# A change to a kernel

A Trainium2 kernel in Tile for eight cores. Each change is traced through the code before it is run; then its result is given, and at the end why.

## The inputs

From the reference program:

~~~python
kernel_name = 'mk_xattn_ffn_d1_seqx_r4_3297f5'
~~~

The reference program's inputs, by name, type and shape, before any split over the cores:

~~~text
x: bfloat16 [32, 256, 256]
ctx_1024: bfloat16 [32, 77, 256]
L0_xattn_Wq: bfloat16 [256, 256]
L0_xattn_bq: bfloat16 [256]
L0_xattn_Wk: bfloat16 [256, 256]
L0_xattn_bk: bfloat16 [256]
L0_xattn_Wv: bfloat16 [256, 256]
L0_xattn_bv: bfloat16 [256]
L0_xattn_Wo: bfloat16 [256, 256]
L0_xattn_bo: bfloat16 [256]
L0_ffn_w1_w: bfloat16 [1024, 256]
L0_ffn_w1_s: bfloat16 [1024]
L0_ffn_w2_w: bfloat16 [1024, 256]
L0_ffn_w2_s: bfloat16 [1024]
L0_ffn_h1_w: bfloat16 [1024, 1024]
L0_ffn_h1_s: bfloat16 [1024]
L0_ffn_h2_w: bfloat16 [1024, 1024]
L0_ffn_h2_s: bfloat16 [1024]
L0_ffn_w3_w: bfloat16 [256, 1024]
L0_ffn_w3_s: bfloat16 [256]
~~~

## The kernel

This version passes the check below.

~~~python
from concourse import mybir
import concourse.bass as bass
AF = mybir.ActivationFunctionType
ALU = mybir.AluOpType
BF = mybir.dt.bfloat16
F32 = mybir.dt.float32
I32 = mybir.dt.int32
AX = mybir.AxisListType
ALL = ("core_a", "core_b", "hbm")
P = 128
NB = 4
CUT = 4
TK = 77
H = 8
NEG = -1.0e30
EPS = 1e-5
SCALE = 32.0 ** -0.5
def input_shard_spec():
    return {
        "x": (ALL, None, None),
        "ctx_1024": (ALL, None, None),
        "L0_ffn_w1_w": (ALL, None),
        "L0_ffn_w1_s": (ALL,),
        "L0_ffn_w2_w": (ALL, None),
        "L0_ffn_w2_s": (ALL,),
        "L0_ffn_h1_w": (ALL, None),
        "L0_ffn_h1_s": (ALL,),
        "L0_ffn_h2_w": (ALL, None),
        "L0_ffn_h2_s": (ALL,),
        "L0_ffn_w3_w": (None, ALL),
    }
def _run(g, n=None):
    while n is None or n > 0:
        if next(g, "end") == "end":
            return
        if n is not None:
            n -= 1
def kernel(tc, ins, outs):
    nc = tc.nc
    out = outs[0]
    x_in = ins["x"]
    ctx_in = ins["ctx_1024"]
    NT = 2 * NB
    with (
        tc.sbuf_pool(name="const", bufs=1) as cp,
        tc.sbuf_pool(name="work", bufs=2) as wp,
        tc.psum_pool(name="psf", bufs=4) as psf,
        tc.psum_pool(name="pss", bufs=2) as pss,
        tc.psum_pool(name="pst", bufs=2) as pst,
    ):
        ENG = mybir.EngineType
        order = tc.manual_schedule(engines={ENG.PE, ENG.Activation, ENG.DVE, ENG.Pool})
        order.__enter__()
        nc.scalar.preload_act_table_set("natural_log_exp_and_others")
        xs = cp.tile([P, NB, 2, 256], BF, name="xs")
        cx = cp.tile([TK, NB, 256], BF, name="cx")
        wn = {n: cp.tile([P, 2, 256], BF, name="n_" + n) for n in ("Wq", "Wk", "Wv", "Wo")}
        bias = cp.tile([P, 2, 2], BF, name="bias")
        bo = cp.tile([P, 256], BF, name="bo")
        bv = cp.tile([TK, 256], BF, name="bv")
        sc = cp.tile([P, 6], BF, name="sc")
        wnat = cp.tile([P, 2560], BF, name="wnat")
        w3nat = cp.tile([P, 2, P], BF, name="w3nat")
        offs = {"w1": (0, 256), "w2": (256, 256), "h1": (512, 1024), "h2": (1536, 1024)}
        wz = cp.tile([P, 512], BF, name="wz")
        nc.vector.memset(wz[:], 0.0)
        def warm(n, w=512):
            ps = psf.tile([P, 512], F32, name="pz", tag="f")
            for _ in range(n):
                nc.tensor.matmul(ps[:, 0:w], wz[:, 0:P], wz[:, 0:w], start=True, stop=True)
        blk = cp.tile([P, 4, TK], BF, name="blk")
        ident = cp.tile([P, P], BF, name="ident")
        nc.vector.memset(ident[:], 1.0)
        nc.vector.memset(blk[:], 1.0)
        nc.gpsimd.affine_select(out=ident[:], in_=ident[:], pattern=[[-1, P]], compare_op=ALU.is_equal,
                                fill=0.0, base=0, channel_multiplier=1)
        def ldw(e, n):
            e.dma_start(out=wn[n][:], in_=ins["L0_xattn_" + n].rearrange("(t p) d -> p t d", p=P))
        def ldf(e, n):
            o, w = offs[n]
            e.dma_start(out=wnat[:, o:o + w], in_=ins[f"L0_ffn_{n}_w"][:])
        def lds(e, n):
            i = list(offs).index(n)
            e.dma_start(out=sc[:, i:i + 1], in_=ins[f"L0_ffn_{n}_s"].rearrange("(p o) -> p o", o=1))
        nc.sync.dma_start(out=xs[:, 0], in_=x_in[0].rearrange("(t p) d -> p t d", p=P))
        ldw(nc.scalar, "Wk")
        nc.sync.dma_start(out=cx[:], in_=ctx_in.rearrange("b k d -> k b d"))
        ldw(nc.scalar, "Wq")
        ldf(nc.sync, "w1")
        ldf(nc.sync, "w2")
        lds(nc.sync, "w1")
        lds(nc.sync, "w2")
        ldf(nc.sync, "h1")
        ldw(nc.sync, "Wv")
        ldw(nc.sync, "Wo")
        ldf(nc.sync, "h2")
        nc.sync.dma_start(out=w3nat[:], in_=ins["L0_ffn_w3_w"].rearrange("(t p) i -> p t i", p=P))
        nc.sync.dma_start(out=sc[:, 4:6], in_=ins["L0_ffn_w3_s"].rearrange("(t p) -> p t", p=P))
        nc.sync.dma_start(out=xs[:, 1:NB], in_=x_in[1:NB].rearrange("b (t p) d -> p b t d", p=P))
        for i, n in enumerate(("bk", "bq")):
            nc.gpsimd.dma_start(out=bias[:, i], in_=ins["L0_xattn_" + n].rearrange("(t p) -> p t", p=P))
        lds(nc.gpsimd, "h1")
        lds(nc.gpsimd, "h2")
        nc.gpsimd.affine_select(out=blk[:], in_=blk[:], pattern=[[-32, 4], [0, TK]], compare_op=ALU.is_ge,
                                fill=0.0, base=0, channel_multiplier=1)
        nc.gpsimd.affine_select(out=blk[:], in_=blk[:], pattern=[[32, 4], [0, TK]], compare_op=ALU.is_ge,
                                fill=0.0, base=31, channel_multiplier=-1)
        nc.gpsimd.dma_start(out=bv[:], in_=ins["L0_xattn_bv"][:].partition_broadcast(TK))
        nc.gpsimd.dma_start(out=bo[:], in_=ins["L0_xattn_bo"][:].partition_broadcast(P))
        w12a = cp.tile([P, 8, 4, P], BF, name="w12a")
        h1a = cp.tile([P, 8, 8, P], BF, name="h1a")
        h2a = cp.tile([P, 8, 8, P], BF, name="h2a")
        w3a = cp.tile([P, 8, 256], BF, name="w3a")
        oall = cp.tile([P, NT, 8, 256], BF, name="oall")
        groups = [list(range(8))]
        NSEND = 5 + CUT
        coll_cm = tc.collective(replica_groups=groups, shared_outs=[w12a[:], h1a[:], h2a[:], w3a[:], oall[:]],
                                sems=4 + NSEND)
        coll = coll_cm.__enter__()
        kflat = cp.tile([P, NB, 8 * TK], BF, name="kblk")
        kblk = kflat[:].rearrange("p b (m j k) -> p b m j k", m=2, j=4)
        mask = cp.tile([P, 4, TK], BF, name="mask")
        nc.vector.memset(mask[:], 0.0)
        vext = cp.tile([TK, NB, H, 33], BF, name="vext")
        nc.vector.memset(vext[:, :, :, 32:33], 1.0)
        epst = cp.tile([P, 1], F32, name="epst")
        nc.vector.memset(epst[:], EPS)
        biasf = cp.tile([P, 2, 2], F32, name="biasf")
        def ln_rstd(srcs, act):
            return ln_fin(ln_stats(srcs), len(srcs), act)
        def ln_raw(src):
            st = wp.tile([P, 6], F32, name="st", bufs=4)
            nc.vector.bn_stats(out=st[:], in_=src)
            return st
        def ln_aggr(raws):
            mv = wp.tile([P, len(raws), 2], F32, name=f"mv{len(raws)}", bufs=4)
            for i, st in enumerate(raws):
                nc.vector.bn_aggr(out=mv[:, i], in_=st[:])
            return mv
        def ln_stats(srcs):
            return ln_aggr([ln_raw(s_) for s_ in srcs])
        def ln_fin(mv, n, act):
            y = wp.tile([P, n], I32, name=f"y{n}", bufs=4)
            yf = y[:].bitcast(F32)
            a = wp.tile([P, n], F32, name=f"a{n}", bufs=4)[:]
            if act:
                nc.scalar.activation(out=a, in_=mv[:, :, 1], func=AF.Ln, bias=epst[:])
                nc.scalar.activation(out=yf, in_=a, func=AF.Exp, scale=-0.5)
            else:
                e = nc.gpsimd
                v = wp.tile([P, n], F32, name=f"v{n}", bufs=4)[:]
                e.tensor_scalar(out=v, in0=mv[:, :, 1], scalar1=EPS, scalar2=None, op0=ALU.add)
                e.tensor_scalar(out=y[:], in0=v.bitcast(I32), scalar1=-0.5, scalar2=1597463007.0,
                                op0=ALU.mult, op1=ALU.add)
                for _ in range(2):
                    e.tensor_tensor(out=a, in0=yf, in1=yf, op=ALU.mult)
                    e.tensor_tensor(out=a, in0=a, in1=v, op=ALU.mult)
                    e.tensor_scalar(out=a, in0=a, scalar1=-0.5, scalar2=1.5, op0=ALU.mult, op1=ALU.add)
                    e.tensor_tensor(out=yf, in0=a, in1=yf, op=ALU.mult)
            return mv, yf
        def ln_apply(dst, src, mvy, i, e=None):
            mv, yf = mvy
            return (e or nc.vector).tensor_scalar(out=dst, in0=src, scalar1=mv[:, i, 0:1], scalar2=yf[:, i:i + 1],
                                    op0=ALU.subtract, op1=ALU.mult)
        def evac(e, dst, src):
            if e is nc.scalar:
                nc.scalar.copy(out=dst, in_=src)
            else:
                return nc.vector.tensor_copy(out=dst, in_=src)
        def transp2(dst, src, eng, early=True):
            ps = pst.tile([P, 2, P], BF, name="pT", tag="t") if early else pss.tile([P, 2, P], BF, name="pTs", tag="S")
            for k in range(2):
                nc.tensor.transpose(ps[:, k], src[:, k * P:(k + 1) * P], ident[:])
            return evac(eng, dst, ps[:])
        wT = {n: cp.tile([P, 2, 256], BF, name="t_" + n) for n in wn}
        wt_ps = {}
        def wtrans(n, ev=True):
            ps = psf.tile([P, 2, 256], BF, name="pWT", tag="f")
            for t in range(2):
                for k in range(2):
                    nc.tensor.transpose(ps[:, k, t * P:(t + 1) * P], wn[n][:, t, k * P:(k + 1) * P], ident[:])
            wt_ps[n] = ps
            if ev:
                wt_evac(n)
        def wt_evac(n):
            nc.scalar.copy(out=wT[n][:], in_=wt_ps[n][:])
        cT = cp.tile([P, 2, NB, TK], BF, name="cT")
        def ctx_T(b0, n):
            pc = psf.tile([P, 2, NB, 80], BF, name="pc", tag="f")
            for i in range(n):
                for k in range(2):
                    nc.tensor.transpose(pc[:, k, i, 0:TK], cx[:, b0 + i, k * P:(k + 1) * P], ident[0:TK, 0:TK])
            return pc
        def ctx_ev(pc, b0, n, eng):
            evac(eng, cT[:, :, b0:b0 + n], pc[:, :, 0:n, 0:TK])
        def kproj_mm(b0, n):
            pk = psf.tile([P, 2, n, TK], F32, name="pk", tag="f")
            for m in range(2):
                for k in range(2):
                    nc.tensor.matmul(pk[:, m], wT["Wk"][:, k, m * P:(m + 1) * P], cT[:, k, b0:b0 + n],
                                     start=k == 0, stop=k == 1)
            return pk
        def kproj_ev(pk, b0, b, m):
            nc.vector.scalar_tensor_tensor(
                out=kblk[:, b, m], in0=pk[:, m, b - b0].unsqueeze(1).to_broadcast([P, 4, TK]),
                scalar=biasf[:, 0, m:m + 1], in1=blk[:], op0=ALU.add, op1=ALU.mult)
        def vproj_mm(b):
            pv = psf.tile([TK, 256], F32, name="pv", tag="f")
            for k in range(2):
                nc.tensor.matmul(pv[:], cT[:, k, b], wT["Wv"][:, k], start=k == 0, stop=k == 1)
            return pv
        def vproj_ev(pv, b):
            nc.vector.tensor_tensor(
                out=vext[:, b, :, 0:32], in0=pv[:].rearrange("p (h d) -> p h d", d=32),
                in1=bv[:].rearrange("p (h d) -> p h d", d=32), op=ALU.add)
        def vproj(b):
            vproj_ev(vproj_mm(b), b)
        xb = cp.tile([P, NT, 256], F32, name="xb")
        x1s, xT1s = {}, {}
        def resid(e, ts):
            for t in ts:
                e.tensor_tensor(out=xb[:, t], in0=xs[:, t // 2, t % 2], in1=bo[:], op=ALU.add)
        def s_xhat(st, t, mvy, i, e=None):
            st["xh"] = wp.tile([P, 256], BF, name="xh", bufs=3)
            ln_apply(st["xh"][:], xs[:, t // 2, t % 2], mvy, i, e)
        def s_xT(st, t, eng=None):
            st["xT"] = wp.tile([P, 2, P], BF, name="xT", bufs=3)
            transp2(st["xT"][:], st["xh"], eng or nc.vector, t < 2)
        def s_q(st, t):
            pq = pst.tile([P, 2, P], F32, name="pq", tag="t") if t < 2 else pss.tile([P, 2, P], F32, name="pqs", tag="S")
            for m in range(2):
                for k in range(2):
                    nc.tensor.matmul(pq[:, m], wT["Wq"][:, k, m * P:(m + 1) * P], st["xT"][:, k],
                                     start=k == 0, stop=k == 1)
            st["qT"] = wp.tile([P, 2, P], BF, name="qT", bufs=3)
            nc.vector.tensor_tensor(out=st["qT"][:], in0=pq[:],
                                    in1=biasf[:, 1].unsqueeze(2).to_broadcast([P, 2, P]), op=ALU.add)
        def s_S(st, t, m):
            b = t // 2
            if m == 0:
                st["Sm"] = wp.tile([P, H, TK], BF, name="Sm", bufs=3)
                st["Pm"] = wp.tile([P, H, TK], BF, name="Pm", bufs=3)
            S = pss.tile([P, 4, TK], F32, name="S", tag="S")
            hs = slice(4 * m, 4 * m + 4)
            pe_mask = t == 0
            if pe_mask:
                nc.tensor.matmul(S[:], ident[:], mask[:], start=True, stop=False)
            nc.tensor.matmul(S[:], st["qT"][:, m], kflat[:, b, 4 * TK * m:4 * TK * (m + 1)], start=not pe_mask, stop=True)
            if t % 2 == 0 and not pe_mask:
                nc.vector.tensor_tensor(out=S[:], in0=S[:], in1=mask[:], op=ALU.add)
            st["S", m] = S
        def s_mx(st, m):
            st["mx", m] = wp.tile([P, 4, 1], F32, name="mx", bufs=4)
            nc.vector.tensor_reduce(out=st["mx", m][:, :, 0], in_=st["S", m][:], axis=AX.X, op=ALU.max)
        def s_sub(st, m):
            nc.vector.tensor_tensor(out=st["Sm"][:, 4 * m:4 * m + 4], in0=st["S", m][:],
                                    in1=st["mx", m][:].to_broadcast([P, 4, TK]), op=ALU.subtract)
        def s_exp(st, h0, h1):
            nc.scalar.activation(out=st["Pm"][:, h0:h1], in_=st["Sm"][:, h0:h1], func=AF.Exp, scale=SCALE)
        def s_PT(st, t, m, eng=None):
            if m == 0:
                st["PT"] = wp.tile([TK, H, P], BF, name="PT", bufs=3)
            hs = slice(4 * m, 4 * m + 4)
            pP = pst.tile([TK, 4, P], BF, name="pP", tag="t")
            for h in range(4):
                nc.tensor.transpose(pP[:, h], st["Pm"][:, 4 * m + h], ident[:])
            evac(eng or nc.vector, st["PT"][:, hs], pP[:])
        def s_PV(st, t):
            s_PV1(st, t)
            s_PV2(st)
        def s_PV1(st, t):
            pO = pst.tile([P, H, 33], F32, name="pO", tag="t")
            for h in range(H):
                nc.tensor.matmul(pO[:, h], st["PT"][:, h], vext[:, t // 2, h], start=True, stop=True)
            st["pO"] = pO
        def s_PV2(st):
            pO = st["pO"]
            rz = wp.tile([P, H, 1], F32, name="rz", bufs=3)
            nc.vector.reciprocal(out=rz[:], in_=pO[:, :, 32:33])
            st["O"] = wp.tile([P, H, 32], BF, name="O", bufs=3)
            nc.vector.tensor_tensor(out=st["O"][:], in0=pO[:, :, 0:32], in1=rz[:].to_broadcast([P, H, 32]), op=ALU.mult)
        def s_OT(st, t):
            st["OT"] = wp.tile([P, 2, P], BF, name="OT", bufs=3)
            transp2(st["OT"][:], st["O"][:].rearrange("p h d -> p (h d)"), nc.scalar)
        def s_Wo(st, t):
            py = pst.tile([P, 256], F32, name="py", tag="t")
            for k in range(2):
                nc.tensor.matmul(py[:], st["OT"][:, k], wT["Wo"][:, k], start=k == 0, stop=k == 1)
            st["py"] = py
        def s_x1(st, t):
            x1s[t] = wp.tile([P, 256], F32, name="x1", bufs=6)
            nc.vector.tensor_tensor(out=x1s[t][:], in0=st["py"][:], in1=xb[:, t], op=ALU.add)
        def s_x1hat(st, t, mvy, i):
            st["xh1"] = wp.tile([P, 256], BF, name="xh1", bufs=3)
            return ln_apply(st["xh1"][:], x1s[t][:], mvy, i)
        def ln_in(ts):
            return ln_fin(ln_stats([xs[:, t // 2, t % 2] for t in ts]), len(ts), False)
        sts = [{} for _ in range(NT)]
        cur = {}
        def f_in(ts, by_tanh=False):
            N = len(ts) * P
            G = 512 // N
            xT1 = xT1s[ts]
            hT = wp.tile([P, 8, N], BF, name="hT", tag="hg", bufs=6)
            cur[ts] = hT
            for mp in range(8 // G):
                p1 = psf.tile([P, G, N], F32, name="p1", tag="f")
                p2 = psf.tile([P, G, N], F32, name="p2", tag="f")
                th = wp.tile([P, G, N], BF, name="th", tag="th", bufs=3)
                cuts = [(0, G)] if mp < 8 // G - 1 else [(0, G // 2), (G // 2, G)]
                for pp, w0 in ((p1, 0), (p2, 2)):
                    for i in range(G):
                        for k in range(2):
                            nc.tensor.matmul(pp[:, i], w12a[:, G * mp + i, w0 + k], xT1[:, k], start=k == 0, stop=k == 1)
                    if w0 == 0:
                        for c0, c1 in cuts:
                            nc.scalar.activation(out=th[:, c0:c1], in_=p1[:, c0:c1], func=AF.Tanh if by_tanh else AF.Silu,
                                                 scale=0.5 if by_tanh else 1.0)
                        yield
                if by_tanh:
                    u = wp.tile([P, G, N], F32, name="u", tag="u", bufs=2)
                    nc.vector.scalar_tensor_tensor(out=u[:], in0=th[:], scalar=1.0, in1=p1[:], op0=ALU.add, op1=ALU.mult)
                    nc.vector.scalar_tensor_tensor(out=hT[:, G * mp:G * mp + G], in0=u[:], scalar=0.5, in1=p2[:],
                                                   op0=ALU.mult, op1=ALU.mult)
                else:
                    for c0, c1 in cuts:
                        nc.vector.tensor_tensor(out=hT[:, G * mp + c0:G * mp + c1], in0=th[:, c0:c1], in1=p2[:, c0:c1],
                                                op=ALU.mult)
                yield
        def f_hid(ts, wa):
            N = len(ts) * P
            G = 512 // N
            src = cur[ts]
            g = wp.tile([P, 8, N], BF, name="g", tag="hg", bufs=6)
            for mp in range(8 // G):
                p1 = psf.tile([P, G, N], F32, name="p1", tag="f")
                for i in range(G):
                    for k in range(8):
                        nc.tensor.matmul(p1[:, i], wa[:, G * mp + i, k], src[:, k], start=k == 0, stop=k == 7)
                        if (i * 8 + k + 1) * N % 1024 == 0 and (i, k) != (G - 1, 7):
                            yield
                cuts = [(0, G)] if mp < 8 // G - 1 or len(ts) > 1 else [(0, G // 2), (G // 2, G)]
                for c0, c1 in cuts:
                    nc.scalar.activation(out=g[:, G * mp + c0:G * mp + c1], in_=p1[:, c0:c1], func=AF.Gelu)
                yield
            cur[ts] = g
        sem_i = [4]
        ov = out.rearrange("(r q) t d -> r q t d", r=8).rearrange("r q (t p) d -> (q t) p r d", p=P)
        def f_out(ts):
            n = len(ts)
            ob = wp.tile([P, n, 256], BF, name=f"ob{n}")
            p3 = psf.tile([P, 2, 256], F32, name="p3", tag="f")
            src = cur[ts]
            for i, t in enumerate(ts):
                for k in range(8):
                    nc.tensor.matmul(p3[:, i], src[:, k, i * P:(i + 1) * P], w3a[:, k], start=k == 0, stop=k == 7)
                if i < n - 1:
                    yield
            for i, t in enumerate(ts):
                nc.vector.tensor_tensor(out=ob[:, i], in0=p3[:, i], in1=x1s[t][:], op=ALU.add)
            yield
            cut = CUT if ts == (NT - 1,) else 1
            for c in range(cut):
                r = slice(c * P // cut, (c + 1) * P // cut)
                recv = coll.sems[sem_i[0]]
                sem_i[0] += 1
                dst = oall[r, ts[0]:ts[0] + n]
                inc = coll.remote_dma_broadcast_einops(dst, ob[r], remote_sem=recv, repeat="R p t f -> S p t R f")
                coll.wait_inc(recv, inc, acquire=[dst])
                for t in ts:
                    nc.sync.dma_start(out=ov[t][r], in_=oall[r, t])
        diag = cp.tile([P, 6, P], BF, name="diag")
        mine = []
        def mk_diag(e, i, n, f=None):
            e.tensor_tensor(out=diag[:, i:i + n], in0=ident[:].unsqueeze(1).to_broadcast([P, n, P]),
                            in1=sc[:, i:i + n].unsqueeze(2).to_broadcast([P, n, P]), op=ALU.mult)
        def shard_T(i, o, nblk, mt, m0, eng):
            ps = psf.tile([P, nblk, P], F32, name="pw", tag="f")
            for k in range(nblk):
                s_ = wnat[:, o + k * P:o + (k + 1) * P] if i < 4 else w3nat[:, k]
                d_ = i + k if i == 4 else (i + k // 2 if i == 0 else i)
                nc.tensor.matmul(ps[:, k], s_, diag[:, d_], start=True, stop=True)
            evac(eng, mt[:, m0:m0 + nblk], ps[:])
        mt12 = cp.tile([P, 4, P], BF, name="mine12")
        mth1 = cp.tile([P, 8, P], BF, name="mineh1")
        mth2 = cp.tile([P, 8, P], BF, name="mineh2")
        mt3 = cp.tile([P, 2, P], BF, name="mine3")
        def send(pi, dst, mt):
            if pi < 3:
                inc = coll.remote_dma_broadcast_einops(dst[:], mt[:], remote_sem=coll.sems[pi], repeat="R p k f -> S p R k f")
            else:
                inc = coll.remote_dma_broadcast_einops(dst[:], mt[:].rearrange("p k f -> p (k f)"),
                                                       remote_sem=coll.sems[pi], repeat="R p f -> S p R f")
            mine.append((pi, inc, dst))
        def xT1_for(ts):
            tl = wp.tile([P, 2, len(ts) * P], BF, name=f"xT1_{len(ts)}", bufs=4)
            xT1s[ts] = tl
            return [tl[:, :, i * P:(i + 1) * P] for i in range(len(ts))]
        (d1,) = xT1_for((1,))
        (d0,) = xT1_for((0,))
        A, B = {}, {}
        mvA = ln_stats([xs[:, 0, 1]])
        mvB = ln_stats([xs[:, 0, 0]])
        warm(11, 256)
        wtrans("Wk", False)
        pc = ctx_T(0, 1)
        yA = ln_fin(mvA, 1, True)
        wt_evac("Wk")
        warm(1, 256)
        wtrans("Wq", False)
        s_xhat(A, 1, yA, 0)
        ctx_ev(pc, 0, 1, nc.vector)
        nc.vector.tensor_copy(out=biasf[:, 0], in_=bias[:, 0])
        nc.scalar.copy(out=wT["Wq"][:, 0], in_=wt_ps["Wq"][:, 0])
        nc.scalar.copy(out=wT["Wq"][:, 1], in_=wt_ps["Wq"][:, 1])
        nc.vector.tensor_copy(out=biasf[:, 1], in_=bias[:, 1])
        s_xT(A, 1)
        mk_diag(nc.gpsimd, 0, 2)
        mk_diag(nc.gpsimd, 2, 1)
        yB = ln_fin(mvB, 1, True)
        pk0 = kproj_mm(0, 1)
        s_xhat(B, 0, yB, 0, nc.gpsimd)
        kproj_ev(pk0, 0, 0, 0)
        s_q(A, 1)
        kproj_ev(pk0, 0, 0, 1)
        warm(3, 256)
        s_S(A, 1, 0)
        s_mx(A, 0)
        shard_T(0, 0, 4, mt12, 0, nc.scalar)
        s_S(A, 1, 1)
        s_mx(A, 1)
        s_sub(A, 0)
        s_sub(A, 1)
        wtrans("Wv")
        send(0, w12a, mt12)
        mk_diag(nc.gpsimd, 3, 1)
        nc.gpsimd.affine_select(out=mask[:], in_=mask[:], pattern=[[0, 4], [-1, TK]], compare_op=ALU.is_ge,
                                fill=NEG, base=0, channel_multiplier=1)
        resid(nc.gpsimd, (1, 0))
        mk_diag(nc.gpsimd, 4, 2)
        warm(2, 256)
        s_xT(B, 0)
        s_exp(A, 0, 4)
        vproj(0)
        s_exp(A, 4, 8)
        s_PT(A, 1, 0)
        s_PT(A, 1, 1)
        s_q(B, 0)
        shard_T(2, 512, 4, mth1, 0, nc.scalar)
        s_PV1(A, 1)
        s_PV2(A)
        shard_T(2, 1024, 4, mth1, 4, nc.scalar)
        wtrans("Wo")
        send(1, h1a, mth1)
        s_S(B, 0, 0)
        s_mx(B, 0)
        s_sub(B, 0)
        s_OT(A, 1)
        s_S(B, 0, 1)
        s_mx(B, 1)
        s_exp(B, 0, 4)
        pc = ctx_T(1, 3)
        shard_T(3, 1536, 4, mth2, 0, nc.scalar)
        s_Wo(A, 1)
        s_x1(A, 1)
        mvA = ln_stats([x1s[1][:]])
        shard_T(3, 2048, 4, mth2, 4, nc.scalar)
        send(2, h2a, mth2)
        s_sub(B, 1)
        warm(2, 512)
        yA = ln_fin(mvA, 1, True)
        s_exp(B, 4, 8)
        s_x1hat(A, 1, yA, 0)
        s_PT(B, 0, 0)
        nc.scalar.preload_act_table_set("silu_and_others")
        ctx_ev(pc, 1, 3, nc.scalar)
        warm(2, 512)
        transp2(d1, A["xh1"], nc.vector)
        raw2 = ln_raw(xs[:, 1, 0])
        s_PT(B, 0, 1)
        raw3 = ln_raw(xs[:, 1, 1])
        y23 = ln_fin(ln_aggr([raw2, raw3]), 2, False)
        def arrived(n):
            for pi, inc, dst in mine[:n]:
                coll.wait_inc(coll.sems[pi], inc, acquire=[dst[:]])
            del mine[:n]
        arrived(2)
        f1 = f_in((1,))
        _run(f1, 1)
        s_PV1(B, 0)
        s_PV2(B)
        pk0 = kproj_mm(1, 1)
        kproj_ev(pk0, 1, 1, 0)
        kproj_ev(pk0, 1, 1, 1)
        _run(f1, 1)
        s_OT(B, 0)
        _run(f1, 1)
        s_Wo(B, 0)
        s_x1(B, 0)
        shard_T(4, 0, 2, mt3, 0, nc.scalar)
        send(3, w3a, mt3)
        _run(f1, 1)
        for i in range(2):
            s_xhat(sts[2 + i], 2 + i, y23, i)
        yB = ln_rstd([x1s[0][:]], False)
        arrived(2)
        pv1 = vproj_mm(1)
        vproj_ev(pv1, 1)
        resid(nc.gpsimd, range(2, NT))
        def on(f, *a):
            return lambda: f(*a)
        kept = {}
        def it_ln1(ts):
            def a():
                kept[ts] = ln_in(ts)
            def b():
                for i, t in enumerate(ts):
                    s_xhat(sts[t], t, kept[ts], i)
            return [a, b]
        def it_q(ts):
            return [on(f, sts[t], t) for f in (s_xT, s_q) for t in ts]
        def it_S(ts):
            def f(t, m):
                s_S(sts[t], t, m)
                s_mx(sts[t], m)
                s_sub(sts[t], m)
            return [on(f, t, m) for m in range(2) for t in ts]
        def it_rest(ts, ds):
            def ex():
                for t in ts:
                    s_exp(sts[t], 0, H)
            def wo(t):
                s_Wo(sts[t], t)
                s_x1(sts[t], t)
            def nrm():
                kept[ts, 1] = ln_rstd([x1s[t][:] for t in ts], False)
            def hat():
                for i, t in enumerate(ts):
                    s_x1hat(sts[t], t, kept[ts, 1], i)
            def tr(i, t):
                transp2(ds[i], sts[t]["xh1"], nc.vector)
            return ([ex] + [on(s_PT, sts[t], t, m) for m in range(2) for t in ts] + [on(s_PV, sts[t], t) for t in ts]
                    + [on(s_OT, sts[t], t) for t in ts] + [on(wo, t) for t in ts] + [nrm, hat]
                    + [on(tr, i, t) for i, t in enumerate(ts)])
        side = {}
        def at(items, *where):
            where = [(w, n) for w, ns in where for n in ns]
            assert len(items) == len(where), (len(items), len(where))
            for w, f in zip(where, items):
                side.setdefault(w, []).append(f)
        def go(*segs):
            for label, g, *n in segs:
                i = 0
                while not n or i < n[0]:
                    if next(g, "end") == "end":
                        break
                    for f in side.pop((label, i), ()):
                        f()
                    i += 1
            assert not side, list(side)
        def hatB():
            s_x1hat(B, 0, yB, 0)
        def trB():
            transp2(d0, B["xh1"], nc.vector)
        d23, d45 = xT1_for((2, 3)), xT1_for((4, 5))
        d67 = xT1_for((6,)) + xT1_for((7,))
        def kp(b):
            pk = kproj_mm(b, 1)
            for m in range(2):
                kproj_ev(pk, b, b, m)
        at([hatB, trB], ("h1_1", (3, 5)))
        at(it_q((2, 3)), ("h1_1", (1, 2, 2, 3)))
        at(it_S((2, 3)), ("h1_1", (4, 6)), ("h2_1a", (0, 2)))
        at([on(vproj, 2), on(vproj, 3), on(kp, 2), on(kp, 3)], ("h1_1", (7,)), ("h2_1b", (1,)), ("h1_0", (2, 4)))
        at(it_ln1((4, 5)), ("h2_1b", (0,)), ("h1_0", (2,)))
        at(it_rest((2, 3), d23), ("f0", (3,)), ("h2_1b", (2, 3)), ("h1_0", (0, 1, 2, 3, 5, 5, 6, 7, 7)),
           ("h2_0", (5, 6, 7)))
        at(it_q((4, 5)), ("h1_0", (4, 6, 7)), ("h2_0", (0,)))
        at(it_S((4, 5)), ("h2_0", (1, 3, 5, 7)))
        rest = (("h1", (5, 6, 7, 8, 10, 11, 13, 14, 15)), ("h2", (0, 1, 8, 10, 11)))
        at(it_rest((4, 5), d45), ("fb23", (5,)), *((w + "_23", n) for w, n in rest))
        at(it_ln1((6, 7)), ("h1_23", (2, 9)))
        at(it_q((6, 7)), ("h2_23", (2, 3, 4, 5)))
        at(it_S((6, 7)), ("h2_23", (6, 9, 12, 14)))
        at(it_rest((6, 7), d67), ("fb45", (5,)), *((w + "_45", n) for w, n in rest))
        def seg():
            fs = {}
            def lazy(name, f, *a):
                def g():
                    if name not in fs:
                        fs[name] = f(*a)
                    yield from iter(lambda: next(fs[name], "end"), "end")
                return g()
            yield "h1_1", lazy("h1_1", f_hid, (1,), h1a)
            yield "h2_1a", lazy("h2_1", f_hid, (1,), h2a), 4
            yield "f0", lazy("f0", f_in, (0,), True)
            yield "h2_1b", lazy("h2_1", f_hid, (1,), h2a)
            yield "h1_0", lazy("h1_0", f_hid, (0,), h1a)
            yield "h2_0", lazy("h2_0", f_hid, (0,), h2a)
            prev = (1,)
            for ts in ((2, 3), (4, 5)):
                n = "%d%d" % ts
                if ts == (2, 3):
                    yield "o1", lazy("o1", f_out, (1,))
                yield "fa" + n, lazy("f" + n, f_in, ts), 2
                if ts == (2, 3):
                    yield "o0", lazy("o0", f_out, (0,))
                else:
                    yield "o23", lazy("o23", f_out, (2, 3))
                yield "fb" + n, lazy("f" + n, f_in, ts)
                yield "h1_" + n, lazy("h1_" + n, f_hid, ts, h1a)
                yield "h2_" + n, lazy("h2_" + n, f_hid, ts, h2a)
            yield "fa6", lazy("f6", f_in, (6,)), 2
            yield "o45", lazy("o45", f_out, (4, 5))
            yield "fb6", lazy("f6", f_in, (6,))
            yield "f7", lazy("f7", f_in, (7,))
            yield "h1_6", lazy("h1_6", f_hid, (6,), h1a)
            yield "h1_7", lazy("h1_7", f_hid, (7,), h1a)
            yield "h2_6", lazy("h2_6", f_hid, (6,), h2a)
            yield "h2_7a", lazy("h2_7", f_hid, (7,), h2a), 2
            yield "o6", lazy("o6", f_out, (6,))
            yield "h2_7b", lazy("h2_7", f_hid, (7,), h2a)
            yield "o7", lazy("o7", f_out, (7,))
        go(*seg())
        order.__exit__(None, None, None)
        coll_cm.__exit__(None, None, None)
~~~

## The check

Each version is built for the chip and then run in the instruction-level simulator with its race detector on. The run must end, and the outputs must be finite and agree with the reference within bounds. A version can fail by a data race, a semaphore race, a deadlock, NaN or inf, wrong values, a read of memory that it has not written, or a refusal by the build. The simulator fills memory that was never written with NaN and refuses most reads of bytes that still belong to an earlier tile. Tile gives a tile its slot at its first write; tiles of one tag take their slots in the order in which the code first writes them, while other ready work may be reordered; a deadlock over slots is found when the kernel is built.

## Change 1, to the kernel above

~~~diff
--- before.py
+++ after.py
@@ -460,21 +460,22 @@
         s_mx(B, 1)
         s_exp(B, 0, 4)
         pc = ctx_T(1, 3)
+        ctx_ev(pc, 1, 3, nc.scalar)
         shard_T(3, 1536, 4, mth2, 0, nc.scalar)
         s_Wo(A, 1)
         s_x1(A, 1)
         mvA = ln_stats([x1s[1][:]])
-        shard_T(3, 2048, 4, mth2, 4, nc.scalar)
-        send(2, h2a, mth2)
         s_sub(B, 1)
         warm(2, 512)
+        pk0 = kproj_mm(1, 1)
         yA = ln_fin(mvA, 1, True)
         s_exp(B, 4, 8)
         s_x1hat(A, 1, yA, 0)
         s_PT(B, 0, 0)
+        shard_T(3, 2048, 4, mth2, 4, nc.scalar)
+        send(2, h2a, mth2)
         nc.scalar.preload_act_table_set("silu_and_others")
-        ctx_ev(pc, 1, 3, nc.scalar)
-        warm(2, 512)
+        warm(1, 512)
         transp2(d1, A["xh1"], nc.vector)
         raw2 = ln_raw(xs[:, 1, 0])
         s_PT(B, 0, 1)
@@ -489,16 +490,15 @@
         _run(f1, 1)
         s_PV1(B, 0)
         s_PV2(B)
-        pk0 = kproj_mm(1, 1)
+        _run(f1, 1)
         kproj_ev(pk0, 1, 1, 0)
         kproj_ev(pk0, 1, 1, 1)
-        _run(f1, 1)
+        shard_T(4, 0, 2, mt3, 0, nc.scalar)
+        send(3, w3a, mt3)
         s_OT(B, 0)
         _run(f1, 1)
         s_Wo(B, 0)
         s_x1(B, 0)
-        shard_T(4, 0, 2, mt3, 0, nc.scalar)
-        send(3, w3a, mt3)
         _run(f1, 1)
         for i in range(2):
             s_xhat(sts[2 + i], 2 + i, y23, i)
@@ -510,12 +510,12 @@
         def on(f, *a):
             return lambda: f(*a)
         kept = {}
-        def it_ln1(ts):
+        def it_ln1(ts, e=None):
             def a():
                 kept[ts] = ln_in(ts)
             def b():
                 for i, t in enumerate(ts):
-                    s_xhat(sts[t], t, kept[ts], i)
+                    s_xhat(sts[t], t, kept[ts], i, e)
             return [a, b]
         def it_q(ts):
             return [on(f, sts[t], t) for f in (s_xT, s_q) for t in ts]
@@ -568,15 +568,15 @@
             pk = kproj_mm(b, 1)
             for m in range(2):
                 kproj_ev(pk, b, b, m)
-        at([hatB, trB], ("h1_1", (3, 5)))
+        at([hatB, trB], ("h1_1", (3, 6)))
         at(it_q((2, 3)), ("h1_1", (1, 2, 2, 3)))
         at(it_S((2, 3)), ("h1_1", (4, 6)), ("h2_1a", (0, 2)))
         at([on(vproj, 2), on(vproj, 3), on(kp, 2), on(kp, 3)], ("h1_1", (7,)), ("h2_1b", (1,)), ("h1_0", (2, 4)))
-        at(it_ln1((4, 5)), ("h2_1b", (0,)), ("h1_0", (2,)))
-        at(it_rest((2, 3), d23), ("f0", (3,)), ("h2_1b", (2, 3)), ("h1_0", (0, 1, 2, 3, 5, 5, 6, 7, 7)),
+        at(it_ln1((4, 5), nc.gpsimd), ("h2_1b", (0,)), ("h1_0", (2,)))
+        at(it_rest((2, 3), d23), ("f0", (3,)), ("h2_1b", (3,)), ("h1_0", (0, 1, 2, 3, 4, 5, 6, 6, 7, 7)),
            ("h2_0", (5, 6, 7)))
-        at(it_q((4, 5)), ("h1_0", (4, 6, 7)), ("h2_0", (0,)))
-        at(it_S((4, 5)), ("h2_0", (1, 3, 5, 7)))
+        at(it_q((4, 5)), ("h1_0", (5, 7)), ("h2_0", (0, 0)))
+        at(it_S((4, 5)), ("h2_0", (2, 3, 6, 7)))
         rest = (("h1", (5, 6, 7, 8, 10, 11, 13, 14, 15)), ("h2", (0, 1, 8, 10, 11)))
         at(it_rest((4, 5), d45), ("fb23", (5,)), *((w + "_23", n) for w, n in rest))
         at(it_ln1((6, 7)), ("h1_23", (2, 9)))
~~~

### Trace

1. Hunks in order.
 - Hunk 1: `ctx_ev(pc, 1, 3, nc.scalar)` moves up next to `ctx_T`. `pk0 = kproj_mm(1, 1)` moves up (psf tag "f", 4 slots). The second h2 `shard_T` and `send(2, ...)` move below `s_PT(B, 0, 0)`. `warm(2, 512)` becomes `warm(1, 512)`.
 - Hunk 2: the second `_run(f1, 1)` goes before both `kproj_ev`. The w3 `shard_T` and `send(3, ...)` go before `s_OT(B, 0)`.
 - Hunk 3: `it_ln1` gains `e`, passed to `s_xhat`.
 - Hunk 4: new places for `trB`, `it_rest((2, 3))`, `it_q((4, 5))`, `it_S((4, 5))`; `it_ln1((4, 5), nc.gpsimd)`.

2. Early `ctx_ev`. It reads `pc[:, :, 0:3, 0:TK]`, which `ctx_T(1, 3)` writes just above for i = 0..2, k = 0..1. It writes `cT[:, :, 1:4]`. The first reader is now the moved `kproj_mm(1, 1)`, which reads `cT[:, k, 1:2]` and `wT["Wk"]`; both writers precede it. The copy now sits after `s_exp(B, 0, 4)` on ScalarE, and depends only on the transposes.

3. Activation tables. The h2 copy still comes before the silu preload, and `s_exp(B, 4, 8)` does too. The Trainium skill's page on ScalarE activation LUTs puts cheap functions such as copy in every set, so neither position of a copy matters.

4. How many steps does `f_in((1,))` have? N=128, G=4, two values of mp. The first `yield` lies inside `if w0 == 0:`, the second at the end of the mp body, giving 4 steps. Step 1 writes p1 and th; step 2 writes p2 and hT blocks 0..3; step 3 writes the next p1; step 4 the next p2 and hT blocks 4..7. Four `_run(f1, 1)` calls remain, so hT is complete.

5. Does the long life of `pk0` deadlock tag "f"? First writes in order: warm(2), pk0, pw (second half of h2), warm(1), p1, p2, pw (w3), p1', p2'. When p2 is first written, four tiles have come from pk0 onward: pk0, pw, warm, p1. The readers of `pk0` are the two `kproj_ev`, which now follow on VectorE the `tensor_tensor` that reads p2. Were slots handed out strictly in rotation, p2 would need pk0's slot, while pk0's release would stand behind p2's reader in the fixed VectorE order: a cycle.

6. That suspicion is tested against the allocator. Tile's scheduler takes a slot from a free pool, and a tile is released when all its own accessors are done. The warm tile is accessed by one PE matmul ahead of p2, and nobody reads it. The pw tile is released by `evac(nc.scalar, mth2[:, 4:8])`, which waits only for its own matmuls and for `s_exp(B, 4, 8)` ahead of it on ScalarE. p1 is released by its Silu. So p2 has the warm tile's slot, whatever `pk0` does. Live at worst: pk0, pw, p1, p2, which is four. The cycle therefore does not form under a free pool; it stays the narrowest point of the change.

7. After p2: hT blocks 0..3 free p2, and `kproj_ev(pk0, 1, 1, 0)` and `(…, 1)` free pk0. The w3 pw needs one slot and is evacuated by ScalarE. p1' and p2' then follow with at most one other tile held. `pk0` as a Python name: the b=0 evacuations ran long before the reassignment, and the new tile has n=1, indexed by `b - b0` = 0.

8. `kblk[:, 1]` is first read by `s_S` for t=2 at h1_1 step 4, after both evacuations. `blk` and `biasf[:, 0]` are written far earlier.

9. Sends. `mine` is filled in order 0, 1, 2 before the first `arrived(2)`, which takes 0 and 1. `send(3)` is appended after it, and the second `arrived(2)` takes 2 and 3. Each `send` still follows the copies that fill `mth2` or `mt3`. `mth2[:, 0:4]` is written by the shard_T left in place, `[:, 4:8]` by the moved one. `diag[:, 4:6]` comes from `mk_diag(nc.gpsimd, 4, 2)` earlier. Semaphores keep one sender index each, and every core sends 0..2 before waiting, so no cross-core cycle is added.

10. `s_PT(B, 0, 0)` reads `Pm[:, 0:4]`, filled by `s_exp(B, 0, 4)`. It needs nothing from the moved shard_T.

11. GpSimd xhat for 4 and 5. Operands: `xs`, `mv[:, i, 0:1]`, `yf[:, i:i+1]`, output `xh`, all in SBUF, so the rule against GpSimd in PSUM is kept. Both scalars are fp32. The same form already runs in `s_xhat(B, 0, yB, 0, nc.gpsimd)`. What is new is that the same engine wrote yf. The GPSIMD reference warns that consecutive Pool instructions do not order different Q7 cores; here each partition's scalar is read by the core that owns it, and Tile tracks this RAW dependency and makes the wait anyway. The Newton steps are issued at h2_1b step 0, the apply at h1_0 step 2.

12. Counts in `at`. `it_rest((2, 3))` has 1+4+2+2+2+2+2 = 15 items. Places: f0 1, h2_1b 1, h1_0 10, h2_0 3, which is 15. `it_q`: 2+2 = 4. `it_S`: 4. hatB/trB: 2. All the asserts hold.

13. Do the indices exist? `f_hid` for one tile yields at k=7 of i=0,1,2 and once at the end: 4 per mp, 8 in all, indices 0..7. h2_1b has 4 left, so 3 exists. f0 has 0..3. Nothing stays in `side`.

14. Order for (2, 3): exp f0:3; PT(2,0) h2_1b:3; PT(3,0), PT(2,1), PT(3,1) at h1_0:0,1,2; PV2 at 3, PV3 at 4; OT2 at 5; OT3 and Wo2 at 6; Wo3 and nrm at 7; hat at h2_0:5; transposes at 6 and 7. Each comes after its producer. `d23` is read by fa23, later. `vext[:, 1]` comes from `pv1` before `go`.

15. Order for (4, 5): xhat h1_0:2; xT4 at 5, xT5 at 7; q4 and q5 at h2_0:0; S at 2, 3, 6, 7. `kp(2)` runs at h1_0:2, so `kflat[:, 2]` is ready. `trB` at h1_1:6 follows hatB at 3 and precedes f0.

16. Other slots. xh, xT, qT, Sm and Pm have 3 slots each: tile 5 needs one of those left by A, B or 2. xh2, xT2 and qT2 are finished by h2_1a. Sm2 is released by exp at f0:3, ahead of tile 5's Sm at h2_0:3. The "S" and "t" tiles are each opened and evacuated within one item, so two slots suffice. PT2 and PT3 are open together, with 3 slots.

17. Weighing. Data order, counts, operands and semaphores all close. The riskiest new access is p2's first write while `pk0` waits for its readers behind p2's own reader; the free-pool allocation together with the finished `warm(1, 512)` tile closes it. The forecast is a pass, with a residual risk of a slot deadlock at build.

Verdict before the run: it passes the check (chance of passing: 82 in 100).

### Result

The version passed the check.

## Why change 1 passed

A near version read memory that it had not written, or went out of bounds:

~~~text
concourse.bass_interp.WorkerFailure: Worker process crashed during simulation: 1 (exit code 1), 2 (exit code 1), 3 (exit code 1), 4 (exit code 1), 5 (exit code 1), 6 (exit code 1), 8 (exit code 1)
Worker 1 raised RuntimeError: Attempt to read data for sbuf tensor hT_466 (id: 83) accessed memory that's uninitialized
(The other workers' errors are in this exception's `raised`, and on stderr.)
~~~

From that version to this one:

~~~diff
--- before.py
+++ after.py
@@ -491,4 +491,5 @@
         s_PV1(B, 0)
         s_PV2(B)
+        _run(f1, 1)
         kproj_ev(pk0, 1, 1, 0)
         kproj_ev(pk0, 1, 1, 1)
~~~

The easiest break is the hand count of `_run(f1, 1)`. `f_in((1,))` has N=128 and G=4, so `range(8 // G)` makes two trips. Each trip yields once after the p1 half and once after writing four blocks of `hT`, so four steps are needed. The changed text has four calls: after `arrived(2)`, the added one after `s_PV2(B)`, one after `s_OT(B, 0)`, one after `s_x1(B, 0)`. The fourth writes `hT` blocks 4 to 7.

The near version lacks the added call. Its third and last step stops after the second p1, and nothing resumes `f1`, since `seg` begins with `h1_1`. `f_hid((1,), h1a)` reads `src[:, k]` for k = 0 to 7, and `src` is `cur[ts]`, this `hT`. Blocks 4 to 7 are unwritten, which fits "sbuf tensor hT_466 ... uninitialized". The message does not name the reading instruction; that matmul is the likely one.

The original kernel also had four calls, the second of them standing directly after the two `kproj_ev`. The change moves that call ahead of them. The rule comes from the code: a generator writes only as far as it is advanced. The message shows the result of one step too few.

On a chip. No chip run of this version is shown, and a pass in the simulator leaves that open.

The trace in hindsight. The forecast was right. Step 4 decided the case the near version exposes: four steps, four calls, `hT` complete. The last step ranks the slot of p2 as the riskiest place instead. Steps 5 and 6 treat it properly: p2 is written while `pk0` is still held, and the free pool with the finished warm tile leaves it a slot. The pass settles that doubt, since a slot deadlock would have stopped the build. It also settles, for the simulator only, the GpSimd `s_xhat` of step 11 and the schedule counts of steps 12 to 15.

To carry over. When a change moves or merges hand-placed advances of a generator that emits instructions, count its yields against the advances left before the first reader of its output, including the writes after the last inner yield.
